# A change to a kernel

A Trainium2 kernel in Tile for eight cores. Each change is traced through the code before it is run; then its result is given, and at the end why.

## The inputs

From the reference program:

~~~python
kernel_name = 'mk_decoder_preln_d1_seqx_r8_e6a80b'
~~~

The reference program's inputs, by name, type and shape, before any split over the cores:

~~~text
x: bfloat16 [8, 128, 256]
ctx_2048: bfloat16 [8, 128, 256]
L0_attn_wq_codes: bfloat16 [256, 2048]
L0_attn_wq_scales: bfloat16 [8, 2048]
L0_attn_bq: bfloat16 [2048]
L0_attn_wk_codes: bfloat16 [256, 2048]
L0_attn_wk_scales: bfloat16 [8, 2048]
L0_attn_bk: bfloat16 [2048]
L0_attn_wv_codes: bfloat16 [256, 2048]
L0_attn_wv_scales: bfloat16 [8, 2048]
L0_attn_bv: bfloat16 [2048]
L0_attn_wo_codes: bfloat16 [2048, 256]
L0_attn_wo_scales: bfloat16 [64, 256]
L0_attn_bo: bfloat16 [256]
L0_xattn_time_decay: bfloat16 [256]
L0_xattn_time_first: bfloat16 [256]
L0_ffn_W1: bfloat16 [7, 256, 256]
L0_ffn_Wg: bfloat16 [7, 256, 256]
L0_ffn_W2: bfloat16 [7, 256, 256]
L0_ffn_Ws1: bfloat16 [256, 256]
L0_ffn_Wsg: bfloat16 [256, 256]
L0_ffn_Ws2: bfloat16 [256, 256]
L0_ffn_gate_w: bfloat16 [256, 7]
L0_ffn_gate_b: bfloat16 [7]
L0_ffn_biases: bfloat16 [7]
~~~

## The kernel

This version passes the check below.

~~~python
import numpy as np
from concourse import mybir
from concourse.replica_groups import (
    PhysicalAddress,
    get_dma_mask_from_physical,
    logical_to_physical_core_id,
)
BF = mybir.dt.bfloat16
HF = mybir.dt.float16
F32 = mybir.dt.float32
ACT = mybir.ActivationFunctionType
OP = mybir.AluOpType
AX = mybir.AxisListType.X
CORES = ("core_a", "core_b", "hbm")
GROUPS = [list(range(8))]
P = 128
NE = 7
EPS = 1e-5
NEG = -1e38
def input_shard_spec():
    col, row, one = (None, CORES), (CORES, None), (CORES,)
    return {
        "x": (CORES, None, None),
        "ctx_2048": (CORES, None, None),
        "L0_attn_wq_codes": col, "L0_attn_wq_scales": col, "L0_attn_bq": one,
        "L0_attn_wk_codes": col, "L0_attn_wk_scales": col, "L0_attn_bk": one,
        "L0_attn_wv_codes": col, "L0_attn_wv_scales": col, "L0_attn_bv": one,
        "L0_attn_wo_codes": row, "L0_attn_wo_scales": row,
    }
def chip_core(arm, rank):
    return logical_to_physical_core_id(arm.logical - arm.logical % 8 + rank, arm.node_id_4)
def route(arm, rank):
    phys = chip_core(arm, rank)
    pa = PhysicalAddress.from_phys(phys, node_id=arm.node_id_4)
    return {"pid": pa.pnc, "routing_id": pa.rid,
            "dma_engine_mask": get_dma_mask_from_physical(int(arm) % 128, phys)}
def kernel(tc, ins, outs):
    nc = tc.nc
    out = outs[0]
    A = lambda n: ins["L0_attn_" + n]
    X = lambda n: ins["L0_xattn_" + n]
    F = lambda n: ins["L0_ffn_" + n]
    V, S, G, T = nc.vector, nc.scalar, nc.gpsimd, nc.tensor
    with tc.sbuf_pool(name="sb", bufs=1) as sb, tc.psum_pool(name="ps", bufs=1) as ps:
        def bank(tag, bufs, shape=(P, 512), dt=F32):
            return ps.tile(list(shape), dt, name=tag, tag=tag, bufs=bufs)
        def pj():
            return bank("b", 7)
        rscale = float(1.0 / np.sqrt(128.0))
        S.preload_act_table_set("natural_log_exp_and_others")
        cst = sb.tile([P, 512], HF, name="cst")
        V.memset(cst[:], 0.0)
        xs = sb.tile([P, 256], BF, name="xs")
        codes = sb.tile([P, 4, 2, 256], BF, name="codes")
        sc8 = sb.tile([P, 4, 256], BF, name="sc8")
        V.memset(sc8[:], 0.0)
        rows = sb.tile([2, P], BF, name="rows")
        urow = sb.tile([1, 256], BF, name="urow")
        bqr = sb.tile([2, P], BF, name="bqr")
        vrow = sb.tile([1, 512 + 2 * NE], BF, name="vrow")
        ctx = sb.tile([P, 256], BF, name="ctx")
        gw = sb.tile([P, 2, NE], BF, name="gw")
        ld = nc.sync.dma_start
        def load_w(i, n):
            ld(out=codes[:, i], in_=A(n + "_codes").rearrange("(c p) f -> p c f", p=P))
        ld(out=xs[:], in_=ins["x"][0])
        for i, n in enumerate(("wq", "wk", "wv", "wo")):
            load_w(i, n)
            ld(out=sc8[0:8, i], in_=A(n + "_scales")[:, :])
        ld(out=bqr[:], in_=A("bq").rearrange("(a b) -> a b", b=P))
        ld(out=vrow[:, 0:256], in_=A("bv")[None, :])
        ld(out=rows[:], in_=X("time_decay").rearrange("(a b) -> a b", b=P))
        ld(out=urow[:], in_=X("time_first")[None, :])
        ld(out=ctx[:], in_=ins["ctx_2048"][0])
        ld(out=vrow[:, 256:512], in_=A("bo")[None, :])
        ld(out=vrow[:, 512:512 + NE], in_=F("gate_b")[None, :])
        ld(out=vrow[:, 512 + NE:], in_=F("biases")[None, :])
        ld(out=gw[:], in_=F("gate_w").rearrange("(c p) e -> p c e", p=P))
        epst = sb.tile([P, 1], F32, name="epst")
        V.memset(epst[:], EPS)
        negones = sb.tile([P, P], HF, name="negones")
        V.memset(negones[:], -1.0)
        ones = sb.tile([P, P], HF, name="ones")
        V.memset(ones[:], 1.0)
        ident = sb.tile([P, P], HF, name="ident")
        G.affine_select(out=ident[:], in_=ones[:], pattern=[[-1, P]], compare_op=OP.is_equal,
                        fill=0.0, base=0, channel_multiplier=1)
        blk = sb.tile([P, 256], BF, name="blk")
        V.memset(blk[:], 1.0)
        G.affine_select(out=blk[:], in_=blk[:], pattern=[[1, 256]], compare_op=OP.is_ge,
                        fill=0.0, base=0, channel_multiplier=-32)
        G.affine_select(out=blk[:], in_=blk[:], pattern=[[-1, 256]], compare_op=OP.is_ge,
                        fill=0.0, base=31, channel_multiplier=32)
        def warm(n, lhsT=None, width=512):
            for _ in range(n):
                T.matmul(pj()[:, 0:width], cst[:, 0:P] if lhsT is None else lhsT,
                         cst[:, 0:width], start=True, stop=True)
        def layernorm(src, dst, name, pieces=1):
            st = sb.tile([P, 6], F32, name=name + "st")
            mv = sb.tile([P, 2], F32, name=name + "mv")
            rs = sb.tile([P, 2], F32, name=name + "rs")
            V.bn_stats(out=st[:], in_=src)
            V.bn_aggr(out=mv[:], in_=st[:])
            S.activation(out=rs[:, 0:1], in_=mv[:, 1:2], func=ACT.Ln, bias=epst[:])
            S.activation(out=rs[:, 1:2], in_=rs[:, 0:1], func=ACT.Exp, scale=-0.5)
            w_ = 256 // pieces
            for c in range(pieces):
                sl = slice(c * w_, c * w_ + w_)
                V.tensor_scalar(out=dst[:, sl], in0=src[:, sl], scalar1=mv[:, 0:1], scalar2=rs[:, 1:2],
                                op0=OP.subtract, op1=OP.mult)
        def transpose2(dst, src, eng):
            t = pj()
            for c in range(2):
                T.matmul(t[:, c * P:(c + 1) * P], src[:, c * P:(c + 1) * P], ident[:],
                         start=True, stop=True)
            if eng is S:
                S.activation(out=dst, in_=t[:, 0:256], func=ACT.Copy)
            elif eng is V:
                V.tensor_copy(out=dst, in_=t[:, 0:256])
            return t
        fin = sb.tile([P, 8, 256], BF, name="fin")
        G.memset(fin[:], 0.0)
        man = tc.manual_schedule(engines={mybir.EngineType.PE})
        man.__enter__()
        warm(3)
        xn = sb.tile([P, 256], HF, name="xn")
        layernorm(xs[:], xn[:], "ln0")
        warm(4)
        xnT = sb.tile([P, 256], HF, name="xnT")
        transpose2(xnT[:], xn, S)
        xall = sb.tile([P, 8, 256], HF, name="xall")
        with tc.collective(replica_groups=GROUPS, shared_outs=[xall[:]], sems=1) as cc:
            (recv,) = cc.sems
            inc = cc.remote_dma_broadcast_einops(
                xall[:], xnT[:], remote_sem=recv, repeat="R p f -> S p R f")
            cc.wait_inc(recv, inc, acquire=[xall[:]])
            ag = cc.last_trigger
        w = sb.tile([P, 4, 2, 256], HF, name="w")
        def dequant(i):
            t = pj()
            for c in range(2):
                T.matmul(t[:, c * 256:(c + 1) * 256], blk[:, c * P:(c + 1) * P], sc8[:, i], start=True, stop=True)
            V.tensor_tensor(out=w[:, i], in0=t[:].rearrange("p (a f) -> p a f", a=2),
                            in1=codes[:, i], op=OP.mult)
        dequant(0)
        dequant(1)
        dequant(2)
        warm(1)
        dequant(3)
        def after(load):
            tc.add_manual_dep(
                load.ins, ag.ins.name,
                mybir.DependencyInfo(mybir.DependencyClass.Sync, mybir.DependencyReason.DATA),
                reason="behind gather")
        W1 = sb.tile([P, 8, 2, 256], BF, name="W1")
        Wg = sb.tile([P, 8, 2, 256], BF, name="Wg")
        W2 = sb.tile([P, 8, 2, 256], BF, name="W2")
        for t, e, r in ((W1, "Ws1", "W1"), (Wg, "Wsg", "Wg"), (W2, "Ws2", "W2")):
            after(ld(out=t[:, 0], in_=F(e).rearrange("(c p) h -> p c h", p=P)))
            after(ld(out=t[:, 1:8].rearrange("p e c h -> p (e c) h"),
                     in_=F(r).rearrange("e (c p) h -> p (e c) h", p=P)))
        row_ps = pj()
        T.matmul(row_ps[:, 0:256], ones[0:1, :], vrow[:, 0:256], start=True, stop=True)
        bvb = sb.tile([P, 256], F32, name="bvb")
        S.activation(out=bvb[:], in_=row_ps[:, 0:256], func=ACT.Copy)
        warm(3)
        cols_ps = pj()
        T.matmul(cols_ps[:, 0:2], bqr[:], ident[0:2, 0:2], start=True, stop=True)
        cols = sb.tile([P, 6], F32, name="cols")
        S.activation(out=cols[:, 4:6], in_=cols_ps[:, 0:2], func=ACT.Copy, scale=rscale)
        q = sb.tile([P, 2, 8, P], HF, name="q")
        k = sb.tile([P, 2, 8, P], HF, name="k")
        v = sb.tile([P, 8, 256], HF, name="v")
        part = sb.tile([P, 8, 256], HF, name="part")
        def proj_qk(hf):
            sl = slice(4 * hf, 4 * hf + 4)
            for h in range(2):
                for i, dst in ((0, q), (1, k)):
                    t = pj()
                    for c in range(2):
                        T.matmul(t[:], w[:, i, c, h * P:(h + 1) * P], xall[:, sl, c * P:(c + 1) * P],
                                 start=(c == 0), stop=(c == 1))
                    o = dst[:, h, sl].rearrange("p b t -> p (b t)")
                    if i == 0 and hf == 1 and h == 1:
                        S.activation(out=o, in_=t[:], func=ACT.Identity, bias=cols[:, 5:6], scale=rscale)
                    elif i == 0:
                        V.tensor_scalar(out=o, in0=t[:], scalar1=rscale, scalar2=cols[:, 4 + h:5 + h],
                                        op0=OP.mult, op1=OP.add)
                    else:
                        S.activation(out=o, in_=t[:], func=ACT.Copy)
        def proj_v(bp):
            t = pj()
            for j in range(2):
                for c in range(2):
                    T.matmul(t[:, j * 256:(j + 1) * 256], xall[:, 2 * bp + j, c * P:(c + 1) * P], w[:, 2, c],
                             start=(c == 0), stop=(c == 1))
            V.tensor_tensor(out=v[:, 2 * bp:2 * bp + 2], in0=t[:].rearrange("p (a f) -> p a f", a=2),
                            in1=bvb[:, None, :].to_broadcast([P, 2, 256]), op=OP.add)
        ms, dg, pts, ots, rr = {}, {}, {}, {}, {}
        pairs = lambda g: [(n, 2 * g + n // 2, n % 2) for n in range(4)]
        def scores(g):
            s = pj()
            for n, b, h in pairs(g):
                T.matmul(s[:, n * P:(n + 1) * P], q[:, h, b], k[:, h, b], start=True, stop=True)
            m = sb.tile([P, 4], F32, name="m", bufs=2)
            V.tensor_reduce(out=m[:], in_=s[:].rearrange("p (n t) -> p n t", n=4), axis=AX, op=OP.max)
            dg[g] = diag = sb.tile([P, 4, P], HF, name="diag", bufs=2)
            G.tensor_tensor(out=diag[:], in0=ident[:, None, :].to_broadcast([P, 4, P]),
                            in1=m[:, :, None].to_broadcast([P, 4, P]), op=OP.mult)
        def probs(g):
            st = pj()
            for n, b, h in pairs(g):
                T.matmul(st[:, n * P:(n + 1) * P], k[:, h, b], q[:, h, b], start=(n == 0), stop=False)
            T.matmul(st[:], negones[:], dg[g][:].rearrange("p n t -> p (n t)"), start=False, stop=True)
            pts[g] = pt = sb.tile([P, 4, P], HF, name="pt", bufs=2)
            S.activation(out=pt[:].rearrange("p n t -> p (n t)"), in_=st[:], func=ACT.Exp)
        def attend(g):
            pt = pts[g]
            o = pj()
            dps = pj()
            for n, b, h in pairs(g):
                T.matmul(dps[:, n:n + 1], pt[:, n], ones[:, 0:1], start=True, stop=True)
            for n, b, h in pairs(g):
                T.matmul(o[:, n * P:(n + 1) * P], v[:, b, h * P:(h + 1) * P], pt[:, n],
                         start=True, stop=True)
            rr[g] = r = sb.tile([P, 4], F32, name="r", bufs=2)
            V.reciprocal(out=r[:], in_=dps[:, 0:4])
            ots[g] = ot = sb.tile([P, 4, P], HF, name="ot", bufs=2)
            of = ot[:].rearrange("p n t -> p (n t)")
            if g in (0, 2):
                V.tensor_copy(out=of, in_=o[:])
            elif g == 1:
                S.activation(out=of, in_=o[:], func=ACT.Copy)
            else:
                S.activation(out=of[:, 0:256], in_=o[:, 0:256], func=ACT.Copy)
                V.tensor_copy(out=of[:, 256:512], in_=o[:, 256:512])
        def project_out(g):
            ot, r = ots[g], rr[g]
            for j in range(2):
                pp = pj()
                for h in range(2):
                    T.matmul(pp[:, h * 256:(h + 1) * 256], ot[:, 2 * j + h], w[:, 3, h],
                             start=True, stop=True)
                t0 = sb.tile([P, 256], F32, name="t0", bufs=2)
                S.activation(out=t0[:], in_=pp[:, 0:256], func=ACT.Copy, scale=r[:, 2 * j:2 * j + 1])
                V.scalar_tensor_tensor(out=part[:, 2 * g + j], in0=pp[:, 256:512],
                                       scalar=r[:, 2 * j + 1:2 * j + 2],
                                       in1=t0[:], op0=OP.mult, op1=OP.add)
        proj_qk(0)
        proj_v(0)
        proj_v(1)
        scores(0)
        scores(1)
        c2_ps = pj()
        T.matmul(c2_ps[:, 0:2], rows[:], ident[0:2, 0:2], start=True, stop=True)
        S.activation(out=cols[:, 0:2], in_=c2_ps[:, 0:2], func=ACT.Copy)
        wdec = sb.tile([P, 2], F32, name="wdec")
        S.activation(out=wdec[:], in_=cols[:, 0:2], func=ACT.Exp)
        G.tensor_scalar(out=wdec[:], in0=wdec[:], scalar1=-1.0, scalar2=None, op0=OP.mult)
        ctxT = sb.tile([P, 2, P], HF, name="ctxT")
        transpose2(ctxT[:].rearrange("p c t -> p (c t)"), ctx, S)
        row2 = pj()
        T.matmul(row2[:, 0:NE], ones[0:1, :], vrow[:, 512 + NE:], start=True, stop=True)
        biasb = sb.tile([P, NE], F32, name="biasb")
        S.activation(out=biasb[:], in_=row2[:, 0:NE], func=ACT.Copy)
        proj_qk(1)
        proj_v(2)
        proj_v(3)
        scores(2)
        scores(3)
        probs(0)
        probs(1)
        attend(0)
        attend(1)
        probs(2)
        project_out(0)
        probs(3)
        attend(2)
        project_out(1)
        attend(3)
        project_out(2)
        project_out(3)
        parts = sb.tile([P, 8, 256], HF, name="parts")
        with tc.collective(replica_groups=GROUPS, shared_outs=[parts[:]], sems=1) as cc:
            (recv,) = cc.sems
            inc = cc.remote_dma_broadcast_einops(
                parts[:], part[:], remote_sem=recv, rearrange="R p S f -> S p R f")
            cc.wait_inc(recv, inc, acquire=[parts[:]])
        acc = bank("acc", 1)
        res = acc[:, 0:256]
        T.matmul(res, ident[:], xs[:], start=True, stop=False)
        T.matmul(res, ones[0:1, :], vrow[:, 256:512], start=False, stop=False)
        warm(10)
        for r in range(8):
            T.matmul(res, ident[:], parts[:, r], start=False, stop=(r == 7))
        kn = sb.tile([P, 256], HF, name="kn")
        layernorm(res, kn[:], "ln1", pieces=2)
        warm(6)
        kT = transpose2(None, kn, None)
        kT3 = kT[:, 0:256].rearrange("p (c t) -> p c t", c=2)
        pp = sb.tile([P, 2, P + 1], F32, name="pp")
        V.memset(pp[:, :, 0:1], NEG)
        for c in range(2):
            V.tensor_tensor_scan(out=pp[:, c, 1:], data0=wdec[:, c:c + 1].to_broadcast([P, P]), data1=kT3[:, c],
                                 initial=NEG, op0=OP.add, op1=OP.max)
        ku = pj()
        for c in range(2):
            T.matmul(ku[:, c * P:(c + 1) * P], kn[:, c * P:(c + 1) * P], ident[:], start=True, stop=False)
            T.matmul(ku[:, c * P:(c + 1) * P], urow[:, c * P:(c + 1) * P], ones[0:1, :], start=False, stop=True)
        ku3 = ku[:, 0:256].rearrange("p (c t) -> p c t", c=2)
        ea = sb.tile([P, 2, P], F32, name="ea")
        eb = sb.tile([P, 2, P], F32, name="eb")
        en = sb.tile([P, 2, P], HF, name="en")
        eo = sb.tile([P, 2, P], HF, name="eo")
        z = sb.tile([P, 2, P], F32, name="z")
        z1 = sb.tile([P, 2, P], F32, name="z1")
        z2 = sb.tile([P, 2, P], F32, name="z2")
        fo = sb.tile([P, 2, P], HF, name="fo")
        fn = sb.tile([P, 2, P], HF, name="fn")
        V.tensor_tensor(out=ea[:], in0=kT3, in1=pp[:, :, 1:], op=OP.subtract)
        S.activation(out=en[:], in_=ea[:], func=ACT.Exp)
        V.tensor_tensor(out=eb[:], in0=pp[:, :, 0:P], in1=pp[:, :, 1:], op=OP.subtract)
        for c in range(2):
            S.activation(out=eo[:, c], in_=eb[:, c], func=ACT.Exp, bias=wdec[:, c:c + 1])
        V.tensor_tensor(out=z[:], in0=pp[:, :, 0:P], in1=ku3, op=OP.subtract)
        V.tensor_scalar(out=z1[:], in0=z[:], scalar1=0.0, scalar2=None, op0=OP.min)
        S.activation(out=fo[:], in_=z1[:], func=ACT.Exp)
        S.activation(out=z2[:], in_=z[:], func=ACT.Relu)
        S.activation(out=fn[:], in_=z2[:], func=ACT.Exp, scale=-1.0)
        aa = sb.tile([P, 2, P + 1], HF, name="aa")
        bb = sb.tile([P, 2, P + 1], HF, name="bb")
        V.memset(aa[:, :, 0:1], 0.0)
        V.memset(bb[:, :, 0:1], 0.0)
        env = sb.tile([P, 2, P], HF, name="env")
        fnv = sb.tile([P, 2, P], HF, name="fnv")
        num = sb.tile([P, 2, P], HF, name="num")
        den = sb.tile([P, 2, P], HF, name="den")
        lden = sb.tile([P, 2, P], F32, name="lden")
        rden = sb.tile([P, 2, P], HF, name="rden")
        y = sb.tile([P, 2, P], HF, name="y")
        for c in range(2):
            V.tensor_tensor_scan(out=bb[:, c, 1:], data0=eo[:, c], data1=en[:, c],
                                 initial=0.0, op0=OP.mult, op1=OP.add)
        V.tensor_tensor(out=den[:], in0=bb[:, :, 0:P], in1=fo[:], op=OP.mult)
        V.tensor_tensor(out=env[:], in0=en[:], in1=ctxT[:], op=OP.mult)
        V.tensor_tensor_scan(out=aa[:, 0, 1:], data0=eo[:, 0], data1=env[:, 0],
                             initial=0.0, op0=OP.mult, op1=OP.add)
        V.tensor_tensor(out=den[:], in0=den[:], in1=fn[:], op=OP.add)
        S.activation(out=lden[:], in_=den[:], func=ACT.Ln)
        S.activation(out=rden[:], in_=lden[:], func=ACT.Exp, scale=-1.0)
        V.tensor_tensor_scan(out=aa[:, 1, 1:], data0=eo[:, 1], data1=env[:, 1],
                             initial=0.0, op0=OP.mult, op1=OP.add)
        G.tensor_tensor(out=fnv[:], in0=fn[:], in1=ctxT[:], op=OP.mult)
        V.tensor_tensor(out=num[:], in0=aa[:, :, 0:P], in1=fo[:], op=OP.mult)
        V.tensor_tensor(out=num[:], in0=num[:], in1=fnv[:], op=OP.add)
        V.tensor_tensor(out=y[:], in0=num[:], in1=rden[:], op=OP.mult)
        warm(5, lhsT=eo[:, 0])
        warm(4, lhsT=env[:, 0])
        for c in range(2):
            T.matmul(acc[:, c * P:(c + 1) * P], y[:, c], ident[:], start=False, stop=True,
                     skip_group_check=True)
        xf = sb.tile([P, 256], HF, name="xf")
        layernorm(res, xf[:], "ln2", pieces=2)
        warm(5, lhsT=y[:, 0])
        xfT = sb.tile([P, 2, P], HF, name="xfT")
        transpose2(xfT[:].rearrange("p c t -> p (c t)"), xf, V)
        lg = pj()
        for c in range(2):
            T.matmul(lg[:, 0:NE], xfT[:, c], gw[:, c], start=(c == 0), stop=False)
        T.matmul(lg[:, 0:NE], ones[0:1, :], vrow[:, 512:512 + NE], start=False, stop=True)
        mx = sb.tile([P, 1], F32, name="mx")
        V.tensor_reduce(out=mx[:], in_=lg[:, 0:NE], axis=AX, op=OP.max, negate=True)
        ge = sb.tile([P, NE], F32, name="ge")
        gs = sb.tile([P, 1], F32, name="gs")
        S.activation(out=ge[:], in_=lg[:, 0:NE], func=ACT.Exp, bias=mx[:], accum_out=gs[:])
        gr = sb.tile([P, 1], F32, name="gr")
        V.reciprocal(out=gr[:], in_=gs[:])
        bp8 = sb.tile([P, 8], F32, name="bp8")
        V.memset(bp8[:], NEG)
        V.scalar_tensor_tensor(out=bp8[:, 0:NE], in0=ge[:], scalar=gr[:], in1=biasb[:],
                               op0=OP.mult, op1=OP.add)
        top = sb.tile([P, 8], F32, name="top")
        V.max(out=top[:], in_=bp8[:])
        V.memset(top[:, 3:8], 3e38)
        left = sb.tile([P, 8], F32, name="left")
        V.match_replace(out=left[:], in_to_replace=top[:], in_values=bp8[:], imm_value=-3e38)
        sel = sb.tile([P, NE], F32, name="sel")
        gsel = sb.tile([P, 1], F32, name="gsel")
        V.scalar_tensor_tensor(out=sel[:], in0=left[:, 0:NE], scalar=-2e38, in1=ge[:],
                               op0=OP.is_lt, op1=OP.mult, accum_out=gsel[:])
        gr2 = sb.tile([P, 1], F32, name="gr2")
        V.reciprocal(out=gr2[:], in_=gsel[:])
        wt = sb.tile([P, NE], HF, name="wt")
        V.tensor_scalar(out=wt[:], in0=sel[:], scalar1=gr2[:], scalar2=None, op0=OP.mult)
        wB = sb.tile([P, NE, P], HF, name="wB")
        hws = {}
        def up(e):
            u = pj()
            for half, wt_ in ((0, W1), (1, Wg)):
                for hc in range(2):
                    reg = u[:, half * 256 + hc * P: half * 256 + (hc + 1) * P]
                    for c in range(2):
                        T.matmul(reg, wt_[:, e, c, hc * P:(hc + 1) * P], xfT[:, c],
                                 start=(c == 0), stop=(c == 1))
            sl = sb.tile([P, 2, P], HF, name="sl", bufs=4)
            S.activation(out=sl[:].rearrange("p c t -> p (c t)"), in_=u[:, 0:256], func=ACT.Silu)
            hh = sb.tile([P, 2, P], HF, name="hh", bufs=8)
            V.tensor_tensor(out=hh[:].rearrange("p c t -> p (c t)"), in0=u[:, 256:512],
                            in1=sl[:].rearrange("p c t -> p (c t)"), op=OP.mult)
            hws[e] = hh
        def weigh(e):
            hw = sb.tile([P, 2, P], HF, name="hw", bufs=8)
            (G if e in (3, 5) else V).tensor_tensor(
                out=hw[:], in0=hws[e][:], in1=wB[:, e - 1:e].to_broadcast([P, 2, P]), op=OP.mult)
            hws[e] = hw
        def down(e):
            for hc in range(2):
                T.matmul(res, hws[e][:, hc], W2[:, e, hc], start=False, stop=(e == 0 and hc == 1),
                         skip_group_check=True)
        for e in range(1, 6):
            up(e)
        wps = [pj(), pj()]
        for e in range(NE):
            T.matmul(wps[e // 4][:, (e % 4) * P:(e % 4 + 1) * P], wt[:, e:e + 1].to_broadcast([P, P]),
                     ident[:], start=True, stop=True)
        S.activation(out=wB[:, 0:4].rearrange("p e t -> p (e t)"), in_=wps[0][:], func=ACT.Copy)
        V.tensor_copy(out=wB[:, 4:7].rearrange("p e t -> p (e t)"), in_=wps[1][:, 0:3 * P])
        for e in range(1, 6):
            weigh(e)
        up(6)
        weigh(6)
        up(7)
        weigh(7)
        up(0)
        for e in (1, 2, 4, 3, 6, 5, 7, 0):
            down(e)
        mine = sb.tile([P, 256], BF, name="mine")
        V.tensor_copy(out=mine[:], in_=res)
        man.__exit__(None, None, None)
        with tc.collective(replica_groups=GROUPS, shared_outs=[fin[:]], sems=1) as cc:
            (recv,) = cc.sems
            for arm in tc.SwitchCoreId([mybir.EngineType.Pool]):
                r = arm.logical % 8
                if r:
                    cc.remote_dma(fin[:, r], mine[:], remote_sem=recv, **route(arm, 0))
                else:
                    inc = sum(get_dma_mask_from_physical(chip_core(arm, k), int(arm) % 128).bit_count()
                              for k in range(1, 8))
                    cc.wait_entry_barrier(synchronizes=[fin[:]])
                    cc.wait_inc(recv, inc, acquire=[fin[:, 1:8]])
        o3 = out.rearrange("r p f -> p r f")
        nc.sync.dma_start(out=o3[:, 0], in_=mine[:])
        nc.sync.dma_start(out=o3[:, 1:8], in_=fin[:, 1:8])
~~~

## The check

Each version is built for the chip and then run in the instruction-level simulator with its race detector on. The run must end, and the outputs must be finite and agree with the reference within bounds. A version can fail by a data race, a semaphore race, a deadlock, NaN or inf, wrong values, a read of memory that it has not written, or a refusal by the build. The simulator fills memory that was never written with NaN and refuses most reads of bytes that still belong to an earlier tile. Tile gives a tile its slot at its first write; tiles of one tag take their slots in the order in which the code first writes them, while other ready work may be reordered; a deadlock over slots is found when the kernel is built.

## Change 1, to the kernel above

~~~diff
--- before.py
+++ after.py
@@ -108,6 +108,7 @@
                 sl = slice(c * w_, c * w_ + w_)
                 V.tensor_scalar(out=dst[:, sl], in0=src[:, sl], scalar1=mv[:, 0:1], scalar2=rs[:, 1:2],
                                 op0=OP.subtract, op1=OP.mult)
+            return mv, rs
         def transpose2(dst, src, eng):
             t = pj()
             for c in range(2):
@@ -261,8 +262,12 @@
         transpose2(ctxT[:].rearrange("p c t -> p (c t)"), ctx, S)
         row2 = pj()
         T.matmul(row2[:, 0:NE], ones[0:1, :], vrow[:, 512 + NE:], start=True, stop=True)
-        biasb = sb.tile([P, NE], F32, name="biasb")
-        S.activation(out=biasb[:], in_=row2[:, 0:NE], func=ACT.Copy)
+        T.matmul(row2[:, NE:2 * NE], ones[0:1, :], vrow[:, 512:512 + NE], start=True, stop=True)
+        for c in range(2):
+            T.matmul(row2[:, 2 * NE:3 * NE], ones[:], gw[:, c], start=(c == 0), stop=(c == 1))
+        rowb = sb.tile([P, 3 * NE], F32, name="rowb")
+        S.activation(out=rowb[:], in_=row2[:, 0:3 * NE], func=ACT.Copy)
+        biasb, gbb, csb = rowb[:, 0:NE], rowb[:, NE:2 * NE], rowb[:, 2 * NE:3 * NE]
         proj_qk(1)
         proj_v(2)
         proj_v(3)
@@ -293,91 +298,121 @@
         warm(10)
         for r in range(8):
             T.matmul(res, ident[:], parts[:, r], start=False, stop=(r == 7))
+        man.__exit__(None, None, None)
+        man = tc.manual_schedule(engines={
+            mybir.EngineType.PE, mybir.EngineType.DVE, mybir.EngineType.Activation})
+        man.__enter__()
+        def pair(name, dt, w_=P):
+            return sb.tile([P, 2, w_], dt, name=name)
         kn = sb.tile([P, 256], HF, name="kn")
-        layernorm(res, kn[:], "ln1", pieces=2)
+        mv1, rs1 = layernorm(res, kn[:], "ln1", pieces=2)
+        std1 = sb.tile([P, 1], F32, name="std1")
+        S.activation(out=std1[:], in_=rs1[:, 0:1], func=ACT.Exp, scale=0.5)
         warm(6)
         kT = transpose2(None, kn, None)
         kT3 = kT[:, 0:256].rearrange("p (c t) -> p c t", c=2)
-        pp = sb.tile([P, 2, P + 1], F32, name="pp")
-        V.memset(pp[:, :, 0:1], NEG)
-        for c in range(2):
-            V.tensor_tensor_scan(out=pp[:, c, 1:], data0=wdec[:, c:c + 1].to_broadcast([P, P]), data1=kT3[:, c],
-                                 initial=NEG, op0=OP.add, op1=OP.max)
         ku = pj()
         for c in range(2):
             T.matmul(ku[:, c * P:(c + 1) * P], kn[:, c * P:(c + 1) * P], ident[:], start=True, stop=False)
             T.matmul(ku[:, c * P:(c + 1) * P], urow[:, c * P:(c + 1) * P], ones[0:1, :], start=False, stop=True)
         ku3 = ku[:, 0:256].rearrange("p (c t) -> p c t", c=2)
-        ea = sb.tile([P, 2, P], F32, name="ea")
-        eb = sb.tile([P, 2, P], F32, name="eb")
-        en = sb.tile([P, 2, P], HF, name="en")
-        eo = sb.tile([P, 2, P], HF, name="eo")
-        z = sb.tile([P, 2, P], F32, name="z")
-        z1 = sb.tile([P, 2, P], F32, name="z1")
-        z2 = sb.tile([P, 2, P], F32, name="z2")
-        fo = sb.tile([P, 2, P], HF, name="fo")
-        fn = sb.tile([P, 2, P], HF, name="fn")
+        kT2 = transpose2(None, kn, None)
+        pp = pair("pp", F32, P + 1)
+        aa, bb = pair("aa", HF, P + 1), pair("bb", HF, P + 1)
+        G.memset(pp[:, :, 0:1], NEG)
+        G.memset(aa[:, :, 0:1], 0.0)
+        G.memset(bb[:, :, 0:1], 0.0)
+        for c in range(2):
+            V.tensor_tensor_scan(out=pp[:, c, 1:], data0=wdec[:, c:c + 1].to_broadcast([P, P]), data1=kT3[:, c],
+                                 initial=NEG, op0=OP.add, op1=OP.max)
+        ea, eb, z, z1, z2, lden = (pair(n, F32) for n in ("ea", "eb", "z", "z1", "z2", "lden"))
+        en, eo, fo, fn, env, fnv, num, den, rden, y, knT = (
+            pair(n, HF) for n in ("en", "eo", "fo", "fn", "env", "fnv", "num", "den", "rden", "y", "knT"))
+        G.tensor_tensor(out=eb[:], in0=pp[:, :, 0:P], in1=pp[:, :, 1:], op=OP.subtract)
         V.tensor_tensor(out=ea[:], in0=kT3, in1=pp[:, :, 1:], op=OP.subtract)
         S.activation(out=en[:], in_=ea[:], func=ACT.Exp)
-        V.tensor_tensor(out=eb[:], in0=pp[:, :, 0:P], in1=pp[:, :, 1:], op=OP.subtract)
+        V.tensor_tensor(out=z[:], in0=pp[:, :, 0:P], in1=ku3, op=OP.subtract)
         for c in range(2):
             S.activation(out=eo[:, c], in_=eb[:, c], func=ACT.Exp, bias=wdec[:, c:c + 1])
-        V.tensor_tensor(out=z[:], in0=pp[:, :, 0:P], in1=ku3, op=OP.subtract)
         V.tensor_scalar(out=z1[:], in0=z[:], scalar1=0.0, scalar2=None, op0=OP.min)
+        V.tensor_scalar(out=z2[:], in0=z[:], scalar1=0.0, scalar2=None, op0=OP.max)
         S.activation(out=fo[:], in_=z1[:], func=ACT.Exp)
-        S.activation(out=z2[:], in_=z[:], func=ACT.Relu)
         S.activation(out=fn[:], in_=z2[:], func=ACT.Exp, scale=-1.0)
-        aa = sb.tile([P, 2, P + 1], HF, name="aa")
-        bb = sb.tile([P, 2, P + 1], HF, name="bb")
-        V.memset(aa[:, :, 0:1], 0.0)
-        V.memset(bb[:, :, 0:1], 0.0)
-        env = sb.tile([P, 2, P], HF, name="env")
-        fnv = sb.tile([P, 2, P], HF, name="fnv")
-        num = sb.tile([P, 2, P], HF, name="num")
-        den = sb.tile([P, 2, P], HF, name="den")
-        lden = sb.tile([P, 2, P], F32, name="lden")
-        rden = sb.tile([P, 2, P], HF, name="rden")
-        y = sb.tile([P, 2, P], HF, name="y")
-        for c in range(2):
-            V.tensor_tensor_scan(out=bb[:, c, 1:], data0=eo[:, c], data1=en[:, c],
+        S.activation(out=knT[:].rearrange("p c t -> p (c t)"), in_=kT2[:, 0:256], func=ACT.Copy)
+        G.tensor_tensor(out=fnv[:], in0=fn[:], in1=ctxT[:], op=OP.mult)
+        def scan(dst, src, c):
+            V.tensor_tensor_scan(out=dst[:, c, 1:], data0=eo[:, c], data1=src[:, c],
                                  initial=0.0, op0=OP.mult, op1=OP.add)
+        scan(bb, en, 0)
+        scan(bb, en, 1)
+        V.tensor_tensor(out=env[:], in0=en[:], in1=ctxT[:], op=OP.mult)
         V.tensor_tensor(out=den[:], in0=bb[:, :, 0:P], in1=fo[:], op=OP.mult)
-        V.tensor_tensor(out=env[:], in0=en[:], in1=ctxT[:], op=OP.mult)
-        V.tensor_tensor_scan(out=aa[:, 0, 1:], data0=eo[:, 0], data1=env[:, 0],
-                             initial=0.0, op0=OP.mult, op1=OP.add)
+        scan(aa, env, 0)
         V.tensor_tensor(out=den[:], in0=den[:], in1=fn[:], op=OP.add)
         S.activation(out=lden[:], in_=den[:], func=ACT.Ln)
         S.activation(out=rden[:], in_=lden[:], func=ACT.Exp, scale=-1.0)
-        V.tensor_tensor_scan(out=aa[:, 1, 1:], data0=eo[:, 1], data1=env[:, 1],
-                             initial=0.0, op0=OP.mult, op1=OP.add)
-        G.tensor_tensor(out=fnv[:], in0=fn[:], in1=ctxT[:], op=OP.mult)
+        scan(aa, env, 1)
+        mcs = sb.tile([P, NE], F32, name="mcs")
+        V.tensor_scalar(out=mcs[:], in0=csb, scalar1=mv1[:, 0:1], scalar2=None, op0=OP.mult)
         V.tensor_tensor(out=num[:], in0=aa[:, :, 0:P], in1=fo[:], op=OP.mult)
+        warm(5, lhsT=eo[:, 0])
+        lgk = pj()
+        for c in range(2):
+            T.matmul(lgk[:, 0:NE], knT[:, c], gw[:, c], start=(c == 0), stop=(c == 1))
+        gx1 = sb.tile([P, NE], F32, name="gx1")
+        V.scalar_tensor_tensor(out=gx1[:], in0=lgk[:, 0:NE], scalar=std1[:], in1=mcs[:],
+                               op0=OP.mult, op1=OP.add)
         V.tensor_tensor(out=num[:], in0=num[:], in1=fnv[:], op=OP.add)
         V.tensor_tensor(out=y[:], in0=num[:], in1=rden[:], op=OP.mult)
-        warm(5, lhsT=eo[:, 0])
         warm(4, lhsT=env[:, 0])
         for c in range(2):
             T.matmul(acc[:, c * P:(c + 1) * P], y[:, c], ident[:], start=False, stop=True,
                      skip_group_check=True)
+        lgy = pj()
+        for c in range(2):
+            T.matmul(lgy[:, 0:NE], y[:, c], gw[:, c], start=(c == 0), stop=(c == 1))
         xf = sb.tile([P, 256], HF, name="xf")
-        layernorm(res, xf[:], "ln2", pieces=2)
+        st2 = sb.tile([P, 6], F32, name="ln2st")
+        mv2 = sb.tile([P, 2], F32, name="ln2mv")
+        rs2 = sb.tile([P, 2], F32, name="ln2rs")
+        gx2 = sb.tile([P, NE], F32, name="gx2")
+        ngc = sb.tile([P, NE], F32, name="ngc")
+        ngl = sb.tile([P, NE], F32, name="ngl")
+        mn = sb.tile([P, 1], F32, name="mn")
+        xfT = pair("xfT", HF)
+        V.bn_stats(out=st2[:], in_=res)
+        V.tensor_tensor(out=gx2[:], in0=lgy[:, 0:NE], in1=gx1[:], op=OP.add)
+        V.bn_aggr(out=mv2[:], in_=st2[:])
+        S.activation(out=rs2[:, 0:1], in_=mv2[:, 1:2], func=ACT.Ln, bias=epst[:])
+        S.activation(out=rs2[:, 1:2], in_=rs2[:, 0:1], func=ACT.Exp, scale=-0.5)
+        V.scalar_tensor_tensor(out=ngc[:], in0=csb, scalar=mv2[:, 0:1], in1=gx2[:],
+                               op0=OP.mult, op1=OP.subtract)
+        def norm(c):
+            sl = slice(c * P, c * P + P)
+            V.tensor_scalar(out=xf[:, sl], in0=res[:, sl], scalar1=mv2[:, 0:1], scalar2=rs2[:, 1:2],
+                            op0=OP.subtract, op1=OP.mult)
+        norm(0)
+        V.scalar_tensor_tensor(out=ngl[:], in0=ngc[:], scalar=rs2[:, 1:2], in1=gbb,
+                               op0=OP.mult, op1=OP.subtract)
+        norm(1)
         warm(5, lhsT=y[:, 0])
-        xfT = sb.tile([P, 2, P], HF, name="xfT")
-        transpose2(xfT[:].rearrange("p c t -> p (c t)"), xf, V)
-        lg = pj()
-        for c in range(2):
-            T.matmul(lg[:, 0:NE], xfT[:, c], gw[:, c], start=(c == 0), stop=False)
-        T.matmul(lg[:, 0:NE], ones[0:1, :], vrow[:, 512:512 + NE], start=False, stop=True)
-        mx = sb.tile([P, 1], F32, name="mx")
-        V.tensor_reduce(out=mx[:], in_=lg[:, 0:NE], axis=AX, op=OP.max, negate=True)
+        xt = [pj(), pj()]
+        for c in range(2):
+            T.matmul(xt[c][:, 0:P], xf[:, c * P:(c + 1) * P], ident[:], start=True, stop=True)
+        V.tensor_copy(out=xfT[:, 0], in_=xt[0][:, 0:P])
+        V.tensor_reduce(out=mn[:], in_=ngl[:], axis=AX, op=OP.min)
         ge = sb.tile([P, NE], F32, name="ge")
         gs = sb.tile([P, 1], F32, name="gs")
-        S.activation(out=ge[:], in_=lg[:, 0:NE], func=ACT.Exp, bias=mx[:], accum_out=gs[:])
+        S.activation(out=ge[:], in_=ngl[:], func=ACT.Exp, bias=mn[:], scale=-1.0, accum_out=gs[:])
+        V.tensor_copy(out=xfT[:, 1], in_=xt[1][:, 0:P])
+        man.__exit__(None, None, None)
+        man = tc.manual_schedule(engines={mybir.EngineType.PE})
+        man.__enter__()
         gr = sb.tile([P, 1], F32, name="gr")
         V.reciprocal(out=gr[:], in_=gs[:])
         bp8 = sb.tile([P, 8], F32, name="bp8")
-        V.memset(bp8[:], NEG)
-        V.scalar_tensor_tensor(out=bp8[:, 0:NE], in0=ge[:], scalar=gr[:], in1=biasb[:],
+        G.memset(bp8[:], NEG)
+        V.scalar_tensor_tensor(out=bp8[:, 0:NE], in0=ge[:], scalar=gr[:], in1=biasb,
                                op0=OP.mult, op1=OP.add)
         top = sb.tile([P, 8], F32, name="top")
         V.max(out=top[:], in_=bp8[:])
@@ -417,20 +452,19 @@
             for hc in range(2):
                 T.matmul(res, hws[e][:, hc], W2[:, e, hc], start=False, stop=(e == 0 and hc == 1),
                          skip_group_check=True)
-        for e in range(1, 6):
+        for e in range(1, 4):
             up(e)
         wps = [pj(), pj()]
         for e in range(NE):
             T.matmul(wps[e // 4][:, (e % 4) * P:(e % 4 + 1) * P], wt[:, e:e + 1].to_broadcast([P, P]),
                      ident[:], start=True, stop=True)
         S.activation(out=wB[:, 0:4].rearrange("p e t -> p (e t)"), in_=wps[0][:], func=ACT.Copy)
-        V.tensor_copy(out=wB[:, 4:7].rearrange("p e t -> p (e t)"), in_=wps[1][:, 0:3 * P])
-        for e in range(1, 6):
+        S.activation(out=wB[:, 4:7].rearrange("p e t -> p (e t)"), in_=wps[1][:, 0:3 * P], func=ACT.Copy)
+        for e in range(1, 4):
             weigh(e)
-        up(6)
-        weigh(6)
-        up(7)
-        weigh(7)
+        for e in range(4, 8):
+            up(e)
+            weigh(e)
         up(0)
         for e in (1, 2, 4, 3, 6, 5, 7, 0):
             down(e)
~~~

### Trace

1. The hunks, in order.
- `layernorm` returns `mv, rs`.
- `row2` (one tag "b" bank) gets columns 7:14 and 14:21. `rowb` [128,21] F32 replaces `biasb`, with slices `biasb`, `gbb`, `csb`.
- The PE manual region closes after the `parts` adds. A second one covers PE, DVE and Activation.
- ln1 keeps its statistics, and `std1` is new. A second transpose `kT2` is added. The first-column memsets and `eb` move to Pool, Relu becomes `OP.max`, and `knT` is added.
- The gate logits come from `lgk`, `lgy`, `mcs`, `gx1`, `gx2`, `ngc` and `ngl` instead of `lg`. ln2 is written out, and `xt` uses two banks.
- The manual region returns to PE only. The `bp8` memset goes to Pool and `in1=biasb` is an access pattern.
- The ups before `wps` drop from five to three, `wB[:, 4:7]` is copied by ScalarE, and the weighs are interleaved with the ups.

2. `row2` flags. The matmul to 0:7 has `start=True, stop=True`, then the one to 7:14 has `start=True`, then 14:21 with `start=(c == 0)` and `start=(c == 1)` false. Does a later start damage an earlier group? The Trainium skill's PSUM page says that `first_mm` clears the bank's bits and not the data. The groups 0:7 and 7:14 are finished by then. At c=0 the columns 14:21 are overwritten and their bits set; c=1 follows at once with no other start between, so it adds. The read `row2[:, 0:3 * NE]` covers exactly 21 written columns.

3. Contents. `ones[:]` is [128,128] and `gw[:, c]` is [128,7], so each output row is the sum over p of gw[p,c,e]. After two trips `csb` is the column sum over all 256 features. `gbb` is vrow[512:519], the `gate_b` load. `biasb` is vrow[519:526], the `biases` load. `rowb` is split at 7 and 14, matching the matmuls. `vrow` and `gw` are loaded at the top.

4. ln1 and `std1`. `rs[:, 0:1]` holds Ln(var+eps), and `rs1[:, 0:1]` is what the new Exp reads with scale 0.5. The result is sqrt(var+eps). `rs[:, 1:2]` goes to another column. `mv1[:, 0:1]` is the mean. Neither tile is rewritten, because ln2 has its own `ln2mv` and `ln2rs`. `layernorm` is no longer called with "ln2", so there is no name clash.

5. Algebra of the logits. Before `y` is added, res = std1*kn + mean1. Then res·gw = std1*(kn·gw) + mean1*csb, and `gx1` is `lgk*std1 + mcs` with `mcs = csb*mv1`. `gx2` adds `lgy`, which is y·gw. `ngc = csb*mean2 - gx2`; `ngl = ngc*rstd2 - gbb`, the negated logit. `mn` is the minimum, hence minus the largest logit. `ACT.Exp` with `scale=-1.0, bias=mn` gives exp(logit - max). The signs agree with the old `negate=True` form.

6. Layouts of those products. `knT` comes from `kT2[:, 0:256]`, whose chunk c is kn[:, c*128:(c+1)*128] transposed: features on partitions, tokens on the free axis. `gw` is "(c p) e -> p c e", so chunk c is features c*128 onward. `y[:, c]` has the same layout, since it is multiplied by `ident` to land in `acc[:, c*P:(c+1)*P]`. `lgk` and `lgy` are therefore [token, 7], each with start at c=0 and an accumulation at c=1 in its own bank.

7. Could rounding flip the top three experts? Before, `xf` in fp16 fed the gate; now `kn` and `y` in fp16 do, with fp32 combination of terms. The relative rounding is the same 2^-11 class. The Exp and Ln errors in `std1` are a hundred or so ULP of fp32, far smaller. Subtracting mean2*csb cancels only a mean part, not the main term. A flip on a near tie is possible in either version, and the exposure does not visibly grow.

8. Operand legality. Pool: `G.memset` on `pp`, `aa`, `bb`, `bp8`; `eb` from `pp` twice; `fnv` from `fn` and `ctxT`. All are SBUF, as the skill's rule on Pool and PSUM demands. Vector: `ea` has `kT3` (PSUM) and `pp`; `z` has `pp` and `ku3`; `gx1` has `lgk` and `mcs`; `gx2` has `lgy` and `gx1`. Each has one PSUM tensor. `ngc` and `ngl` are all SBUF, with inputs from partition 0. PSUM is written only by matmuls.

9. First writes. `pp[:, :, 0:1]` is from Pool and 1: from the scans; `eb` reads 0:P and 1: and `z` reads 0:P, both covered. `aa` and `bb` read 0:P, column 0 from Pool, the rest from `scan`. `env` is written before `scan(aa, env, 0)`. `knT` is written before `lgk`. `z1` and `z2` are both from DVE, so nothing reads the old Relu output. `xfT[:, 0]` and `xfT[:, 1]` are each copied before `up`. Does Pool's `eb` need an order with the DVE scans and its own memset? They are accesses of a tracked tile, so waits are generated for them.

10. Infinities. At t=0 `eb` = -1e38 - pp[1], which stays finite, and Exp gives 0. `z` is about -1e38, `z1` gives fo=0, and `z2` = 0 gives fn=1. `den` is then 1, so its Ln is finite. These are the old values.

11. Fixed order on three engines: is there a cycle? DVE: scans, ea, z, z1, z2, bb scans, env, den, aa 0, den, aa 1, mcs, num, gx1, num, y. ACT: en, eo, fo, fn, knT, lden, rden. `eo` waits for Pool's `eb`, which waits for the scans and for Pool's own memset. `knT` waits for `kT2`, early on PE. `gx1` waits for `lgk`, which waits for `knT` and for the warm on `eo`; both need only z2 and earlier DVE work. `rden` waits for `den`, before `gx1` on DVE. The PE adds of `y` follow `lgk`. Later ACT `rs2` waits for bn_aggr, then `ngl` waits for `rs2`. `ge` waits for `mn`, and `xfT[:, 1]` waits for `xt[1]` and not for `ge`. Every edge points backward in code.

12. Slots of tag "b", seven, numbered from kT=0 as if they rotated: ku=1, kT2=2, warms 3,4,5,6,0, lgk=1, warms 2,3,4,5, lgy=6, warms 0,1,2,3,4, xt=5,6. Slot 0 again needs `ea` and the scans. Slot 1 for `lgk` needs `z`, before `gx1`. Slot 2 needs `knT`, before `lgk` on PE anyway. Slot 1 again needs `gx1`, which precedes `y` on DVE, and that warm uses `y`. On that numbering, slot 6 again (`xt[1]`) needs `gx2`, which precedes norm(0). No wait loops back.

13. Bank `acc`. The ln1 reads finish before `y` is added, since `y` descends from `kn`. The adds use `start=False` and the bits were set by the xs matmul over columns 0:256, so they accumulate. The two norms read `res` before any `down` writes it, through `xfT`. Other starts land in other banks.

14. Expert section. ups 1..3 take three slots and `wps` two, within seven. `wt` does not depend on any up. `hh` has eight buffers for eight ups and `hw` eight for seven, so neither rotates. `sl` with four is consumed by its own `hh`. Between them, `wB[:, 0:4]` and `wB[:, 4:7]` cover e-1 from 0 to 6 before weigh(1)..weigh(7). down(0) uses the unweighted `hh`, as before. `biasb` without `[:]` is already a slice.

15. Forecast. Nothing traced fails. The riskiest new access is the `gx1` read of `lgk` inside a fixed DVE order. It is closed by the ACT `knT` copy placed before `lden`, and by `lgk` needing only `knT` and `eo`. What remains is how the builder treats the three-engine manual region next to free Pool work, and a near-tied expert. A pass is expected.

Verdict before the run: it passes the check (chance of passing: 86 in 100).

### Result

The version passed the check.

## Why change 1 passed

A near version read memory that it had not written, or went out of bounds:

~~~text
concourse.bass_interp.WorkerFailure: Worker process crashed during simulation: 1 (exit code 1), 2 (exit code 1), 3 (exit code 1), 4 (exit code 1), 5 (exit code 1), 6 (exit code 1), 7 (exit code 1), 8 (exit code 1)
Worker 1 raised RuntimeError: Attempt to read data for psum tensor b_284 (id: 29) accessed memory that's potentially conflicting with
- b_239 (line 46, id: 22)
(The other workers' errors are in this exception's `raised`, and on stderr.)
~~~

From that version to this one:

~~~diff
--- before.py
+++ after.py
@@ -263,10 +263,10 @@
         row2 = pj()
         T.matmul(row2[:, 0:NE], ones[0:1, :], vrow[:, 512 + NE:], start=True, stop=True)
-        T.matmul(row2[:, 8:8 + NE], ones[0:1, :], vrow[:, 512:512 + NE], start=True, stop=True)
-        for c in range(2):
-            T.matmul(row2[:, 16:16 + NE], ones[:], gw[:, c], start=(c == 0), stop=(c == 1))
-        rowb = sb.tile([P, 24], F32, name="rowb")
-        S.activation(out=rowb[:, 0:23], in_=row2[:, 0:23], func=ACT.Copy)
-        biasb, gbb, csb = rowb[:, 0:NE], rowb[:, 8:8 + NE], rowb[:, 16:16 + NE]
+        T.matmul(row2[:, NE:2 * NE], ones[0:1, :], vrow[:, 512:512 + NE], start=True, stop=True)
+        for c in range(2):
+            T.matmul(row2[:, 2 * NE:3 * NE], ones[:], gw[:, c], start=(c == 0), stop=(c == 1))
+        rowb = sb.tile([P, 3 * NE], F32, name="rowb")
+        S.activation(out=rowb[:], in_=row2[:, 0:3 * NE], func=ACT.Copy)
+        biasb, gbb, csb = rowb[:, 0:NE], rowb[:, NE:2 * NE], rowb[:, 2 * NE:3 * NE]
         proj_qk(1)
         proj_v(2)
~~~

The place most easily broken is the single ScalarE read of `row2`, which now takes three results at once. In this version the matmuls write columns 0:7, 7:14 and 14:21 (`row2[:, 2 * NE:3 * NE]` with `NE = 7`), and `in_=row2[:, 0:3 * NE]` reads exactly those 21 columns. No column between them is left over.

The near version wrote 0:7, 8:15 and 16:23 but copied `row2[:, 0:23]`. Columns 7 and 15 were read without any write to this tile. Tag "b" has seven banks that its tiles reuse, so those columns still belonged to an earlier tile. The message says this: a read of `b_284` met bytes of `b_239`. It does not name the reading instruction, but the only lines that differ are these, `row2` is the only PSUM tile that they touch, and the version without the gaps passed, so `b_284` is `row2`. That `rowb` columns 7 and 15 were never used afterwards did not help, because the read itself is refused. The rule comes from the check's statement and the message.

The logits built from `gbb` and `csb` also hold: `ngl` is the negated logit and `scale=-1.0, bias=mn` restores it.

On a chip. No chip run of this version is shown, and a pass in the simulator leaves that open.

The trace in hindsight. The forecast was right. Step 2 decided it: "The read `row2[:, 0:3 * NE]` covers exactly 21 written columns", recounted as 7 + 7 + 7 with no gap. The tile count of step 12 holds. Counted from kT, `lgk` is the ninth tile; four warms follow, then `lgy`, five warms and `xt`. The result settles the doubt over the three-engine manual region and the near-tied expert for the check's inputs. Step 7 rested on an estimate.

To carry over. When several small matmul results are packed into one PSUM tile and evacuated by one copy, check that the written column ranges cover the copied range with no gaps, even where the gap values are never used.
